# A change to a kernel

A Trainium2 kernel in Tile. Each change is traced through the code before it is run; then its result is given, and at the end why.

## The inputs

The reference program's inputs, by name, type and shape:

~~~text
L0_attn_hidden_states: float32 [1, 1024, 512]
L0_attn_wq: float32 [512, 6144]
L0_attn_wkv: float32 [512, 8256]
L0_attn_wo: float32 [4096, 512]
L0_ffn_W_gate: float32 [512, 8]
L0_ffn_b_gate: float32 [8]
L0_ffn_W_e: float32 [8, 512, 512]
L0_ffn_b_e: float32 [8, 512]
L1_attn_in_proj_w: float32 [10304, 512]
L1_attn_conv_weight: float32 [6144, 4]
L1_attn_conv_bias: float32 [6144]
L1_attn_dt_bias: float32 [64]
L1_attn_A_log: float32 [64]
L1_attn_D: float32 [64]
L1_attn_norm_weight: float32 [4096]
L1_attn_out_proj_w: float32 [512, 4096]
L1_ffn_W_up: float32 [512, 512]
L1_ffn_gate_w: float32 [4, 512]
L1_ffn_expert_bias: float32 [4]
L1_ffn_lora_A: float32 [4, 8, 512]
L1_ffn_lora_B: float32 [4, 512, 8]
~~~

## The kernel

This version passes the check below. Parts that the changes do not touch are left out, as marked.

~~~python
from contextlib import ExitStack
import concourse.bass as bass
import concourse.tile as tile
from concourse import mybir
from concourse.masks import (
    make_causal_mask,
    make_identity,
    make_lower_triangular,
    make_upper_triangular,
)
from concourse._compat import with_exitstack
F32 = mybir.dt.float32
BF16 = mybir.dt.bfloat16
I32 = mybir.dt.int32
U32 = mybir.dt.uint32
AF = mybir.ActivationFunctionType
ALU = mybir.AluOpType
AX = mybir.AxisListType
PSUM = bass.MemoryType.PSUM
P = 128
S = 1024
D = 512
NT = S // P
KT = D // P
EPS = 1e-5
AH = 32
ADN = 128
ADQ = 192
HG = 4
NE = 8
NS = 2 * S // P + NE - 1
NE1 = 4
RANK = 8
MH = 64
MP = 64
MN = 128
MG = 8
MI = MH * MP
HPG = MH // MG
NCH = S // P
class Tiles:
    def __init__(self, *steps):
        self.steps = steps
        self.under_way = []
        self.fed = 0
    def step(self, feed=True):
        for item in self.under_way:
            t, k = item
            if self.steps[k] is not None:
                self.steps[k](t)
            item[1] += 1
        if feed and self.fed < NT:
            self.steps[0](self.fed)
            self.under_way.append([self.fed, 1])
            self.fed += 1
        self.under_way = [i for i in self.under_way if i[1] < len(self.steps)]
    def flush(self):
        self.step()
        while self.under_way:
            self.step()
@with_exitstack
def macaron_kernel(
    ctx: ExitStack,
    tc: tile.TileContext,
    x_in: bass.AP,
# ... lines 66 to 84 left out
):
    nc = tc.nc
    const = ctx.enter_context(tc.tile_pool(name="const", bufs=1))
    wpool = ctx.enter_context(tc.tile_pool(name="wpool", bufs=4))
    lnp = ctx.enter_context(tc.tile_pool(name="lnp", bufs=2))
    pbig = ctx.enter_context(tc.tile_pool(name="pbig", bufs=2, space=PSUM))
    psml = ctx.enter_context(tc.tile_pool(name="psml", bufs=4, space=PSUM))
    dram = ctx.enter_context(tc.tile_pool(name="dram", bufs=1, space=bass.MemoryType.DRAM))
    rows = dram.tile([S, D], F32, tag="rows", name="rows")
    outs = dram.tile([NS * P, D], F32, tag="outs", name="outs")
    dram = ctx.enter_context(tc.tile_pool(name="dram", bufs=1, space=bass.MemoryType.DRAM))
    decay = [
        dram.tile([NCH // 2, 2, MH * P], F32, tag=f"decay{q}", name="decay")
        for q in range(2)
    ]
    x = const.tile([P, NT, D], F32, tag="x", name="x")
    hT = const.tile([P, KT, S], F32, tag="hT", name="hT")
    x_src = x_in.rearrange("(t p) d -> p t d", p=P)
    for t in range(NT):
        (nc.sync, nc.scalar)[t % 2].dma_start(x[:, t, :], x_src[:, t, :])
    ident = const.tile([P, P], F32, tag="ident", name="ident")
    make_identity(nc, ident)
    neg_half = const.tile([P, 1], F32, tag="neg_half", name="neg_half")
    nc.gpsimd.memset(neg_half, -0.5)
    ones = const.tile([P, P], F32, tag="ones", name="ones")
    nc.gpsimd.memset(ones, 1.0)
    rank8 = const.tile([P, NE], F32, tag="rank8", name="rank8")
    for e in range(NE):
        nc.gpsimd.memset(rank8[:, e : e + 1], float(NE - e))
    gate_w = const.tile([P, KT, NE], F32, tag="gate_w", name="gate_w")
    nc.scalar.dma_start(gate_w, w_gate.rearrange("(k p) e -> p k e", p=P))
    gate_b = const.tile([P, NE], F32, tag="gate_b", name="gate_b")
    nc.scalar.dma_start(gate_b, b_gate.partition_broadcast(P))
    lg = const.tile([P, NT, NE], F32, tag="lg", name="lg")
    slot = [
        const.tile([P, NT], U32, tag=f"slot{i}", name="slot_i") for i in range(2)
    ]
    def weights(src, name):
        w = wpool.tile([P, KT, D], F32, tag="w", name=name)
        nc.sync.dma_start(w, src.rearrange("(k p) c -> p k c", p=P))
        return w
    def rsqrt(dst, src, scale, eps, n):
        nc.vector.tensor_scalar(dst, src, scale, eps, ALU.mult, ALU.add)
        return nc.gpsimd.tensor_tensor(dst, dst, neg_half.to_broadcast([P, n]), ALU.pow)
    def transposes(src, n):
        ps = psml.tile([P, 512], F32, tag="ps", name="ps_tr")
        for i in range(n):
            nc.tensor.transpose(ps[:, i * P : (i + 1) * P], src(i), ident)
        return ps
    def normalize(t, keep=False, pin=False, own=None):
        st = lnp.tile([P, 6], F32, tag="st", name="ln_st")
        nc.vector.bn_stats(st, x[:, t, :])
        mv = lnp.tile([P, 2], F32, tag="mv", name="ln_mv")
        nc.vector.bn_aggr(mv, st)
        rs = lnp.tile([P, 1], F32, tag="rs", name="ln_rs")
# ... lines 140 to 142 left out
        if own is None:
            xn = lnp.tile([P, D], F32, tag="xn", name="ln_xn")
        else:
            xn = own.tile([P, D], F32, tag="own", name="xn_own")
# ... lines 147 to 150 left out
    def transpose_h(t):
        xn = normal.pop(t)
        ps = transposes(lambda i: xn[:, i * P : (i + 1) * P], KT)
        nc.scalar.copy(
            hT[:, :, t * P : (t + 1) * P], ps.rearrange("p (k c) -> p k c", k=KT)
        )
    normal = {}
    narrow = {}
    unit2 = const.tile([P, MP], F32, tag="unit2", name="unit2")
    halves = [const.tile([P, P], F32, tag=f"half{i}", name="halves") for i in range(2)]
# ... lines 161 to 164 left out
    def narrow_by_columns(t, w, n):
        ps = psml.tile([P, 512], F32, tag="ps", name="ps_nc")
        for k in range(KT):
            nc.tensor.matmul(
                ps[(k % 2) * MP : (k % 2) * MP + n, :P],
# ... lines 170 to 176 left out
        if n == MP:
            nc.scalar.copy(nt, ps[:, :P])
        else:
            for i in range(2):
                nc.scalar.copy(nt[i * MP : i * MP + n, :], ps[i * MP : i * MP + n, :P])
        narrow[t] = nt
    def narrow_by_rows(t, n):
        ps = psml.tile([P, 512], F32, tag="ps", name="ps_nr")
        nc.tensor.matmul(
            ps[:, :n], lhsT=narrow.pop(t), rhs=unit2[:, :n], start=True, stop=True
        )
        return ps
    def first_of_max(pool, lg, n, tag):
        tiles = lg.shape[1]
        full = [P, tiles, n]
        rk = rank8[:, NE - n : NE].unsqueeze(1).to_broadcast(full)
        m = pool.tile([P, tiles], F32, tag=f"{tag}m", name=f"{tag}_m")
        nc.vector.tensor_reduce(m, lg, AX.X, ALU.max)
        eq = pool.tile(full, F32, tag=f"{tag}eq", name=f"{tag}_eq")
        nc.vector.tensor_tensor(eq, lg, m.unsqueeze(2).to_broadcast(full), ALU.is_equal)
        nc.vector.tensor_tensor(eq, eq, rk, ALU.mult)
        first = pool.tile([P, tiles], F32, tag=f"{tag}f", name=f"{tag}_f")
        nc.vector.tensor_reduce(first, eq, AX.X, ALU.max)
        sel = pool.tile(full, F32, tag=f"{tag}sel", name=f"{tag}_sel")
        nc.vector.tensor_tensor(
            sel, rk, first.unsqueeze(2).to_broadcast(full), ALU.is_equal
        )
        return sel
    def project(ps, cols, w, c0, n, t0):
        for k in range(KT):
            nc.tensor.matmul(
                ps[:, cols : cols + n],
                lhsT=w[:, k, c0 : c0 + P],
                rhs=hT[:, k, t0 : t0 + n],
                start=(k == 0),
                stop=(k == KT - 1),
            )
    def tokens_times(ps, t, w, n, last=True):
        for k in range(KT):
            nc.tensor.matmul(
                ps[:, :n],
                lhsT=hT[:, k, t * P : (t + 1) * P],
                rhs=w[:, k, :n],
                start=(k == 0),
                stop=(last and k == KT - 1),
            )
    def products(mm, c11, c12, c21, c22):
        shape = list(c11.shape[1:])
        def bank(name):
            ps = psml.tile([P, 512], F32, tag="ps", name=name)
            return ps, ps if len(shape) == 1 else ps.rearrange(
                "p (a b) -> p a b", b=shape[-1]
            )
# ... lines 230 to 249 left out
    def gates(t):
        ps = narrow_by_rows(t, NE)
        nc.vector.tensor_tensor(lg[:, t, :], ps[:, :NE], gate_b, ALU.add)
    def gate_steps(own=None):
        return (
            lambda t: normalize(t, True, own=own),
            transpose_h,
            None,
            lambda t: narrow_by_columns(t, gate_w, NE),
            gates,
        )
    def expert_ffn(tag, before_rows, meanwhile, behind_weights=lambda: None):
        with tc.tile_pool(name=f"{tag}wa", bufs=1) as wap, tc.tile_pool(
            name=f"{tag}r", bufs=1
        ) as rp, tc.tile_pool(name=f"{tag}w", bufs=3) as wk:
            w_all = wap.tile([P, NE, KT, D], F32, tag="w_all", name="w_all")
            b_all = wap.tile([P, NE, D], F32, tag="b_all", name="b_all")
            for e in range(NE):
                nc.sync.dma_start(
                    w_all[:, e, :, :], w_e[e].rearrange("(k p) c -> p k c", p=P)
                )
                if e % 4 == 3:
                    for b in range(e - 3, e + 1):
                        nc.sync.dma_start(b_all[:, b, :], b_e[b].partition_broadcast(P))
            behind_weights()
            lanes = rp.tile([P, P], F32, tag="lanes", name="lanes")
            steps = rp.tile([P, NS + 1], F32, tag="steps", name="steps")
            counts = rp.tile([P, P], I32, tag="counts", name="counts")
            nc.gpsimd.iota(counts, pattern=[[1, P]], base=0, channel_multiplier=0)
            nc.gpsimd.tensor_copy(lanes, counts)
            nc.gpsimd.tensor_scalar(steps, lanes[:, : NS + 1], float(P), None, ALU.mult)
            lane = rp.tile([P, 1], F32, tag="lane", name="lane")
            lane_i = rp.tile([P, 1], I32, tag="lane_i", name="lane_i")
            nc.gpsimd.iota(lane_i, pattern=[[0, 1]], base=0, channel_multiplier=1)
            nc.gpsimd.tensor_copy(lane, lane_i)
            ones_b = rp.tile([P, P], BF16, tag="ones_b", name="ones_b")
            nc.gpsimd.tensor_copy(ones_b, ones)
            at_most = rp.tile([P, P], F32, tag="at_most", name="at_most")
            make_lower_triangular(nc, at_most, val=-1.0, diag=True)
            at_most_b = rp.tile([P, P], BF16, tag="at_most_b", name="at_most_b")
            nc.gpsimd.tensor_copy(at_most_b, at_most)
            by_e = [P, NE, NT]
            going_on = rp.tile(by_e, F32, tag="going_on", name="going_on")
            nc.gpsimd.memset(going_on, 1.0)
            nc.gpsimd.memset(going_on[:, :, 0:1], 0.0)
            before_rows()
            sel1 = first_of_max(rp, lg, NE, "a")
            rest = rp.tile([P, NT, NE], F32, tag="rest", name="rest")
            nc.vector.scalar_tensor_tensor(rest, sel1, -3e38, lg, ALU.mult, ALU.add)
            sel2 = first_of_max(rp, rest, NE, "b")
            both = rp.tile(by_e, BF16, tag="both", name="both")
            nc.vector.tensor_tensor(
                both.rearrange("p e t -> p t e"), sel1, sel2, ALU.add
            )
            sums = rp.tile(by_e, BF16, tag="sums", name="sums")
# ... lines 305 to 312 left out
            ps = psml.tile([P, 512], F32, tag="ps", name="ps_rank")
# ... lines 314 to 331 left out
            more = rp.tile(by_e, F32, tag="more", name="more")
# ... lines 333 to 338 left out
            nt = rp.tile([P, NE], F32, tag="nt", name="n_tiles")
            nc.vector.tensor_reduce(nt, more, AX.X, ALU.add)
            nc.vector.tensor_scalar(nt, nt, 1.0, None, ALU.max)
            ends = rp.tile([P, NE], F32, tag="ends", name="ends")
            nc.vector.tensor_tensor_scan(
                ends, ones[:, :NE], nt, 0.0, ALU.mult, ALU.add
            )
            base = rp.tile([P, NE], F32, tag="base", name="base")
            nc.vector.tensor_tensor(base, ends, nt, ALU.subtract)
            at = rp.tile([P, NT, NE], F32, tag="at", name="at")
            nc.vector.scalar_tensor_tensor(
# ... lines 350 to 356 left out
            pos = rp.tile([P, 2, NT], F32, tag="pos", name="pos")
            for i, sel in enumerate((sel1, sel2)):
                mine = rp.tile([P, NT, NE], F32, tag=f"mine{i}", name="mine")
# ... lines 360 to 363 left out
            past = rp.tile([P, n2, NS + 1], F32, tag="past", name="past_s")
            nc.vector.tensor_tensor(
                past,
                flat.unsqueeze(2).to_broadcast([P, n2, NS + 1]),
                steps.unsqueeze(1).to_broadcast([P, n2, NS + 1]),
                ALU.is_ge,
            )
            tile_of = rp.tile([P, n2], F32, tag="tile_of", name="tile_of")
            nc.vector.tensor_reduce(tile_of, past[:, :, 1:], AX.X, ALU.add)
            row_of = rp.tile([P, n2], F32, tag="row_of", name="row_of")
# ... lines 374 to 376 left out
            inn = rp.tile([P, n2, NS], F32, tag="inn", name="in_s")
            nc.vector.tensor_tensor(
                inn, past[:, :, :NS], past[:, :, 1:], ALU.subtract
            )
            what = rp.tile([P, n2, 2, NS], BF16, tag="what", name="what")
            nc.vector.tensor_tensor(
                what[:, :, 0, :].rearrange("p (i t) s -> p i t s", i=2),
                inn.rearrange("p (i t) s -> p i t s", i=2),
                lanes[:, :NT].unsqueeze(1).unsqueeze(3).to_broadcast([P, 2, NT, NS]),
                ALU.mult,
            )
            nc.vector.tensor_scalar(what[:, :, 1, :], inn, lane, None, ALU.mult)
            at_row = rp.tile([P, n2, P], BF16, tag="at_row", name="at_row")
            ps = psml.tile([P, 512], F32, tag="ps", name="ps_slot")
            for j in range(n2):
# ... lines 392 to 394 left out
                nc.tensor.matmul(
                    ps[:, : 2 * NS],
                    lhsT=at_row[:, j, :],
                    rhs=what[:, j, :, :].rearrange("p i s -> p (i s)"),
# ... lines 399 to 401 left out
            lane_of = rp.tile([P, NS], F32, tag="lane_of", name="lane_of")
            nc.vector.tensor_copy(lane_of, ps[:, NS : 2 * NS])
            token = rp.tile([P, NS], U32, tag="token", name="token")
            nc.vector.scalar_tensor_tensor(
                token, ps[:, :NS], float(P), lane_of, ALU.mult, ALU.add
            )
            gathered, turned = {}, {}
            def gather(s):
                xs = wk.tile([P, D], F32, tag="xs", name="xs")
                nc.gpsimd.indirect_dma_start(
                    out=xs,
                    out_offset=None,
                    in_=rows,
                    in_offset=bass.IndirectOffsetOnAxis(ap=token[:, s : s + 1], axis=0),
                    bounds_check=S - 1,
                    oob_is_err=True,
                )
                gathered[s] = xs
            def turn(s):
                xs = gathered.pop(s)
                ps = transposes(lambda i: xs[:, i * P : (i + 1) * P], KT)
                xt = wk.tile([P, KT, P], F32, tag="xt", name="xt_s")
                nc.scalar.copy(xt.rearrange("p k c -> p (k c)"), ps)
                turned[s] = xt
            for s in range(2):
                gather(s)
            past = rp.tile([P, NS, NE], F32, tag="past_e", name="past")
            nc.vector.tensor_tensor(
                past,
                ends.unsqueeze(1).to_broadcast([P, NS, NE]),
                lanes[:, :NS].unsqueeze(2).to_broadcast([P, NS, NE]),
                ALU.is_le,
            )
            of = rp.tile([P, NS], F32, tag="of", name="of_f")
            nc.vector.tensor_reduce(of, past, AX.X, ALU.add)
            nc.vector.tensor_scalar(of, of, float(NE - 1), None, ALU.min)
            of_i = rp.tile([P, NS], I32, tag="of_i", name="of_i")
            nc.vector.tensor_copy(of_i, of)
            for i in range(2):
                nc.vector.tensor_copy(slot[i], pos[:, i, :])
            turn(0)
            for s in range(NS):
                if s + 2 < NS:
                    gather(s + 2)
                if s + 1 < NS:
                    turn(s + 1)
                xt = turned.pop(s)
                low, high = max(0, s - (NS - NE)), min(s, NE - 1)
                ep = nc.tensor.value_load(of_i[0:1, s : s + 1], min_val=low, max_val=high)
                ev = nc.vector.value_load(of_i[0:1, s : s + 1], min_val=low, max_val=high)
                ps = psml.tile([P, 512], F32, tag="ps", name="ps_e")
                for k in range(KT):
                    nc.tensor.matmul(
                        ps,
                        lhsT=xt[:, k, :],
                        rhs=w_all[:, bass.ds(ep, 1), k, :].rearrange("p e c -> p (e c)"),
                        start=(k == 0),
                        stop=(k == KT - 1),
                    )
                y = wk.tile([P, D], F32, tag="y", name="y_e")
                nc.vector.tensor_tensor(
                    y,
                    ps,
                    b_all[:, bass.ds(ev, 1), :].rearrange("p e c -> p (e c)"),
                    ALU.add,
                )
                nc.scalar.activation(y, y, AF.Relu, scale=0.25)
                nc.scalar.dma_start(outs[s * P : (s + 1) * P, :], y)
                if s > 3 and s % 2 == 0 and meanwhile:
                    meanwhile.pop(0)()
    pairs = {}
    def collect(make):
        def f(t):
            pair = pairs[t] = make()
            for i in range(2):
                tc.keep_in_program_order(
                    nc.gpsimd.indirect_dma_start(
                        out=pair[:, i, :],
                        out_offset=None,
                        in_=outs,
                        in_offset=bass.IndirectOffsetOnAxis(
                            ap=slot[i][:, t : t + 1], axis=0
                        ),
                        bounds_check=NS * P - 1,
                        oob_is_err=True,
                    )
                )
        return f
    def add_pair(t):
        pair = pairs.pop(t)
        for i in range(2):
            nc.vector.tensor_tensor(x[:, t, :], x[:, t, :], pair[:, i, :], ALU.add)
        normalize(t, pin=True)
    class Lora:
        def __init__(self, pool):
            self.store = False
            self.pool = pool
            self.nz = NE1 * RANK
            self.lg_w = pool.tile([P, KT, self.nz + NE1], F32, tag="lg_w", name="lg_w")
            nc.scalar.dma_start(self.lg_w, lora_gate_t.rearrange("(k p) c -> p k c", p=P))
            self.lb_w = pool.tile([self.nz, D], F32, tag="lb_w", name="lb_w")
            nc.scalar.dma_start(self.lb_w, lora_b)
            self.ebias = pool.tile([P, NE1], F32, tag="ebias", name="ebias")
            nc.scalar.dma_start(self.ebias, exp_bias.partition_broadcast(P))
            self.masked, self.turned = {}, {}
        def load(self):
            self.w = weights(up_wt, "w_up")
        def gate(self, t):
            narrow_by_columns(t, self.lg_w, self.nz + NE1)
        def choose(self, t):
            nz = self.nz
            ps = narrow_by_rows(t, nz + NE1)
            lg = self.pool.tile([P, 1, NE1], F32, tag="lg", name="lg1")
            nc.vector.tensor_tensor(lg[:, 0, :], ps[:, nz : nz + NE1], self.ebias, ALU.add)
            sel = first_of_max(self.pool, lg, NE1, "a")
            zm = self.pool.tile([P, NE1, RANK], F32, tag=f"zm{t % 3}", name="zm")
# ... lines 518 to 524 left out
        def turn(self, t):
            nz = self.nz
            zm = self.masked.pop(t)
            pz = psml.tile([P, 512], F32, tag="ps", name="ps_zt")
            nc.tensor.transpose(pz[:nz, :P], zm.rearrange("p e r -> p (e r)"), ident)
            zt = self.pool.tile([nz, P], F32, tag=f"zt{t % 3}", name="zt")
            nc.scalar.copy(zt, pz[:nz, :P])
            self.turned[t] = zt
        def finish(self, t):
            ps = psml.tile([P, 512], F32, tag="ps", name="ps_up")
            tokens_times(ps, t, self.w, D, last=False)
            nc.tensor.matmul(ps, lhsT=self.turned.pop(t), rhs=self.lb_w, start=False, stop=True)
            nc.vector.scalar_tensor_tensor(
                x[:, t, :], ps, 0.5, x[:, t, :], ALU.mult, ALU.add
            )
            if self.store:
                nc.sync.dma_start(out[t * P : (t + 1) * P, :], x[:, t, :])
        def steps(self):
            return (
                normalize,
                transpose_h,
                None,
                self.gate,
                self.choose,
                self.turn,
                None,
                self.finish,
            )
    def sums(pool, a11, a12, a21, a22, name, later=None):
        n = a11.shape[-1]
        ss = pool.tile([P, 3, 2, n], F32, tag=name, name=name)
# ... lines 556 to 561 left out
        ):
            f = lambda c=c, a=a, b=b, op=op: nc.gpsimd.tensor_tensor(c, a, b, op)
            f() if later is None else later.append(f)
        return {1: a11, 2: a12, 3: s4, 4: a22, 5: s1, 6: s2, 7: a21}
    def load_heads(g):
        c0 = g * HG * ADN
        ld = {"wv": weights(wkv[:, AH * ADN + c0 : AH * ADN + c0 + 512], "w_v")}
        ld["wq"] = wqg = wpool.tile([P, KT, D], F32, tag="w", name="w_q")
        wq_h = wq.rearrange("(k p) (h c) -> p k h c", p=P, c=ADQ)
        for k in range(KT):
            nc.sync.dma_start(
                wqg[:, k, :].rearrange("p (h c) -> p h c", c=ADN),
                wq_h[:, k, g * HG : (g + 1) * HG, :ADN],
            )
        ld["wk"] = weights(wkv[:, c0 : c0 + 512], "w_k")
        ld["wo"] = weights(wo[c0 : c0 + 512, :], "w_o")
        return ld
    def left_of_heads(ld, pool, later=None):
        wqg, wkg = ld["wq"], ld["wk"]
        for half in (wqg[:, :2, :], wqg[:, 2:, :]):
            f = lambda w=half: nc.gpsimd.tensor_scalar(
                w, w, float(ADQ) ** -0.5, None, ALU.mult
            )
            f() if later is None else later.append(f)
        return sums(
            pool, wqg[:, :2, :], wqg[:, 2:, :], wkg[:, :2, :], wkg[:, 2:, :], "sqk", later
        )
    def attention(left, causal, first, after):
        with tc.tile_pool(name="a_v", bufs=2) as vp, tc.tile_pool(
            name="a_qk", bufs=2
        ) as qkp, tc.tile_pool(name="a_p", bufs=3) as pp, tc.tile_pool(
            name="a_pt", bufs=1
        ) as ptp, tc.tile_pool(name="a_o", bufs=5) as op, tc.tile_pool(
            name="a_s", bufs=5
        ) as sp, tc.tile_pool(name="a_c", bufs=1) as cp:
            state = {"pending": [], "out": []}
            v_first = vp.tile([P, NT, 512], F32, tag="v", name="v")
            def first_v(t):
                ps = psml.tile([P, 512], F32, tag="ps", name="ps_v")
                tokens_times(ps, t, first["wv"], 512)
                nc.scalar.copy(v_first[:, t, :], ps)
            def pair():
                both = pp.tile([P, S], F32, tag="pr", name="pair")
                return both.rearrange("p (i d) -> p i d", i=2)
            Tiles(collect(pair), None, None, add_pair, transpose_h, None, first_v).flush()
            b11, b12 = hT[:, :2, :512], hT[:, :2, 512:]
            b21, b22 = hT[:, 2:, :512], hT[:, 2:, 512:]
            tt = cp.tile([P, 3, 2, 512], F32, tag="tt", name="tt")
# ... lines 610 to 615 left out
            def scores(qT, kT, qt):
                n = (qt + 1) * P
                if n > 512:
                    ps = pbig.tile([P, S], F32, tag="pb", name="ps_s")
                else:
                    ps = psml.tile([P, 512], F32, tag="ps", name="ps_s")
                for j in range(0, n, 512):
                    m = min(512, n - j)
                    nc.tensor.matmul(
                        ps[:, j : j + m],
# ... lines 626 to 633 left out
                nm = sp.tile([P, 1], F32, tag="nm", name="nm")
                nc.vector.tensor_reduce(nm, ps[:, :n], AX.X, ALU.max, negate=True)
                pr = pp.tile([P, S], F32, tag="pr", name="pr")
                sm = sp.tile([P, 1], F32, tag="sm", name="sm")
# ... lines 638 to 641 left out
            def values(v, hh, pT, oT, qg):
                ps = psml.tile([P, 512], F32, tag="ps", name="ps_o")
# ... lines 644 to 654 left out
            def attend(pr, qt, v, hh, pT, oT, after_head):
                c = (qt % 4) * P
                for j in range(0, qt + 1, 4):
                    nb = min(4, qt + 1 - j)
                    ps = transposes(
                        lambda i: pr[:, (j + i) * P : (j + i + 1) * P], nb
                    )
                    dst = pT[:, j : j + nb, c : c + P]
                    src = ps[:, : nb * P].rearrange("p (b c) -> p b c", c=P)
                    if (qt + j // 4) % 2 == 0:
                        nc.vector.tensor_copy(dst, src)
                    else:
                        nc.scalar.copy(dst, src)
                if qt % 4 == 3:
                    values(v, hh, pT, oT, qt // 4)
                if after_head is not None:
                    after_head()
            def flush(depth):
                while len(state["pending"]) > depth:
                    attend(*state["pending"].pop(0))
            def project_out(w, heads, last):
                for t in range(NT):
                    ps = psml.tile([P, 512], F32, tag="ps", name="ps_wo")
# ... lines 678 to 688 left out
                if last:
                    after.flush()
            def right_out(w):
                b11, b12 = w[:, :2, :256], w[:, :2, 256:]
                b21, b22 = w[:, 2:, :256], w[:, 2:, 256:]
                ts = cp.tile([P, 3, 2, 256], F32, tag="sv", name="to")
                t1, t2, t4 = (ts[:, i, :, :] for i in range(3))
                for c, a, b in ((t1, b12, b11), (t2, b22, t1), (t4, b21, t2), (b12, b22, b12)):
                    nc.gpsimd.tensor_tensor(c, a, b, ALU.subtract)
                return {1: b11, 2: b21, 3: b22, 4: t4, 5: t1, 6: t2, 7: b12}
            def left_out(heads, r):
# ... lines 700 to 703 left out
                s1, s2 = (lnp.tile([P, D], F32, tag="xn", name="so") for _ in range(2))
                s4 = cp.tile([P, D], F32, tag="s4", name="so4")
# ... lines 706 to 715 left out
            def project_out_7(rt, lf, r):
                pa, pb, pc = (
                    psml.tile([P, 512], F32, tag="ps", name=f"ps_wo{i}").rearrange(
# ... lines 719 to 722 left out
                def mm(ps, i, first=False):
                    for j in range(2):
                        for k in range(2):
                            nc.tensor.matmul(
                                ps[:, j, :],
                                lhsT=lf[i][k][:, j * P : (j + 1) * P],
                                rhs=rt[i][:, k, :],
                                start=(first and j == 0 and k == 0),
                                stop=(k == 1),
                                skip_group_check=not (first and j == 0),
                            )
                def add(t0, c0, ps, js=slice(0, 2)):
                    to = x[:, t0 + 2 * r + js.start : t0 + 2 * r + js.stop, c0 : c0 + 256]
                    nc.vector.tensor_tensor(to, to, ps[:, js, :], ALU.add)
# ... lines 737 to 751 left out
            def queue_out(gr):
                def first_round():
                    project_out_7(gr["right_out"], lf[0], 0)
                    lf.append(left_out(gr["heads"], 1))
                lf = [left_out(gr["heads"], 0)]
                state["out"] = [
                    first_round,
                    lambda: project_out_7(gr["right_out"], lf[1], 1),
                ]
            def begin_group(g, old=None):
# ... lines 762 to 764 left out
                v = vp.tile([P, NT, 512], F32, tag="v", name="v")
# ... lines 766 to 775 left out
                for j in (0, 2):
                    def mm_v(ps, i, first, last, j=j):
                        for t in range(2):
                            for k in range(2):
                                nc.tensor.matmul(
                                    ps[:, t * 256 : (t + 1) * 256],
                                    lhsT=right[i][:, k, (j + t) * P : (j + t + 1) * P],
                                    rhs=left_v[i][:, k, :],
                                    start=(first and t == 0 and k == 0),
                                    stop=(last and k == 1),
                                    skip_group_check=not (first and t == 0),
                                )
                    products(
# ... lines 789 to 793 left out
                    )
                if old is not None:
                    old["right_out"] = right_out(old["wo"])
                return ld
            def begin_head(gr, g, hh):
                hd = {"gr": gr, "g": g, "hh": hh}
                hd["qT"] = qT = qkp.tile([P, S], F32, tag="qT", name="qT")
                hd["kT"] = kT = qkp.tile([P, S], F32, tag="kT", name="kT")
                def mm_qk(ps, i, first, last):
                    for k in range(2):
                        nc.tensor.matmul(
                            ps,
                            lhsT=gr["left"][i][:, k, hh * P : (hh + 1) * P],
                            rhs=right[i][:, k, :],
                            start=(first and k == 0),
                            stop=(last and k == 1),
                            skip_group_check=not first,
                        )
                products(mm_qk, qT[:, :512], qT[:, 512:], kT[:, :512], kT[:, 512:])
                hd["oT"] = oT = op.tile([P, S], F32, tag="oT", name="oT")
                gr["heads"].append(oT)
                return hd
            def query_tile(hd, qt, between=None):
                gr, g, hh = hd["gr"], hd["g"], hd["hh"]
                if qt % 4 == 0:
                    hd["pT"] = ptp.tile([P, qt + 4, 512], F32, tag=f"pT{qt}", name="pT")
                pr = scores(hd["qT"], hd["kT"], qt)
                done = None
                if hh == HG - 1 and qt == NT - 1:
                    if g == AH // HG - 1:
                        done = lambda: project_out(gr["wo"], gr["heads"], True)
                    else:
                        done = lambda: queue_out(gr)
                state["pending"].append((pr, qt, gr["v"], hh, hd["pT"], hd["oT"], done))
                if between is not None:
# ... lines 829 to 831 left out
            def begin(n):
                g, hh = n // HG, n % HG
                if hh == 0:
                    nxt["group"] = begin_group(g, nxt.get("group"))
                nxt["head"] = begin_head(nxt["group"], g, hh)
# ... lines 837 to 851 left out
    class Scan:
        def __init__(self, pool):
            nct = MI // P
            tile = lambda shape, name: pool.tile(shape, F32, tag=name, name=name)
            self.conv = tile([P, (MI + 2 * MG * MN) // P, 5], "conv")
            self.dsk = tile([P, nct], "dsk")
            self.nwt = tile([P, nct], "nwt")
            self.d_all = tile([P, nct, 2], "d_all")
            self.w_dt = tile([P, KT, MH], "w_dt")
            self.dtb = tile([P, MH], "dtb")
            self.av = tile([P, MH], "av")
        def load(self):
            self.nw_r = lnp.tile([P, D], F32, tag="xn", name="nw_r")[: MI // P, :P]
            for dst, src in (
                (self.av, a_log.partition_broadcast(P)),
                (self.dtb, dt_bias.partition_broadcast(P)),
                (self.d_all.rearrange("p c i -> p (c i)"), d_skip.partition_broadcast(P)),
                (self.w_dt, in_wt[:, 2 * MI + 2 * MG * MN :].rearrange("(k p) h -> p k h", p=P)),
                (self.nw_r, norm_w.rearrange("(c p) -> c p", p=P)),
                (self.conv, conv_p),
            ):
                nc.sync.dma_start(dst, src)
        def ready(self):
            nc.scalar.activation(self.av, self.av, AF.Exp)
            nc.gpsimd.tensor_scalar(self.av, self.av, -1.0, None, ALU.mult)
            for i in range(2):
                half = slice(i * MP, (i + 1) * MP)
                nc.gpsimd.tensor_copy(self.dsk[half, :], self.d_all[half, :, i])
        def turn(self):
            nct = MI // P
            ps = psml.tile([P, 512], F32, tag="ps", name="ps_nw")
            nc.tensor.transpose(ps[:, :nct], self.nw_r, ident[:nct, :nct])
            nc.scalar.copy(self.nwt, ps[:, :nct])
    def mamba(lora, par):
        conv, dsk, nwt, w_dt, dtb, av = par.conv, par.dsk, par.nwt, par.w_dt, par.dtb, par.av
        nct = MI // P
        with ExitStack() as ms:
            mc = ms.enter_context(tc.tile_pool(name="m_c", bufs=1))
            upper = mc.tile([P, P], F32, tag="upper", name="upper")
            make_upper_triangular(nc, upper, val=1.0, diag=True)
            after = mc.tile([P, P], F32, tag="after", name="after")
            make_lower_triangular(nc, after, val=1.0, diag=False)
            dtp = mc.tile([P, NCH, MH], F32, tag="dtp", name="dtp")
            erev = mc.tile([P, NCH, MH], F32, tag="erev", name="erev")
            etot = mc.tile([P, NCH, MH], F32, tag="etot", name="etot")
            eye8 = mc.tile([P, HPG, P], F32, tag="eye8", name="eye8")
            nc.vector.tensor_copy(eye8, ident.unsqueeze(1).to_broadcast([P, HPG, P]))
            bcp = ms.enter_context(tc.tile_pool(name="m_bc", bufs=2))
            bp = ms.enter_context(tc.tile_pool(name="m_b", bufs=1))
            with tc.tile_pool(name="m_dt", bufs=1) as dp, tc.tile_pool(
                name="m_pair", bufs=3
            ) as pairp:
                nh = NCH // 2
                full = [P, nh, MH]
                def pair():
                    return pairp.tile([P, 2, D], F32, tag="pair", name="pair")
                zs = [dp.tile(full, F32, tag=f"z{q}", name="dt_z") for q in range(2)]
                def steps_of_time(q):
                    z, ch = zs[q], slice(q * nh, (q + 1) * nh)
                    ez = dp.tile(full, F32, tag="ez", name="dt_e")
                    nc.vector.scalar_tensor_tensor(ez, z, -1.0, z, ALU.mult, ALU.min)
                    nc.scalar.activation(ez, ez, AF.Exp)
                    u = dp.tile(full, F32, tag="u", name="dt_u")
                    nc.vector.tensor_scalar(u, ez, 1.0, None, ALU.add)
                    lnu = dp.tile(full, F32, tag="lnu", name="dt_ln")
                    nc.scalar.activation(lnu, u, AF.Ln)
                    nc.vector.tensor_scalar(u, u, -1.0, None, ALU.add)
                    flat = dp.tile(full, F32, tag="flat", name="dt_flat")
# ... lines 920 to 928 left out
                    dta = dp.tile(full, F32, tag="dta", name="dta")
# ... lines 930 to 933 left out
                    ecum = dp.tile(full, F32, tag="ecum", name="ecum")
# ... lines 935 to 939 left out
                    ):
                        ps = psml.tile([P, 512], F32, tag="ps", name="ps_cum")
# ... lines 942 to 951 left out
                    da = dp.tile(full, F32, tag="da", name="da")
                    nc.scalar.activation(da, dta, AF.Exp)
                    dat = dp.tile([MH, nh, 2, P], F32, tag="dat", name="dat")
                    for i, src in ((0, da), (1, ecum)):
                        ps = psml.tile([P, 512], F32, tag="ps", name="ps_da")
# ... lines 957 to 964 left out
                    for i in range(2):
                        nc.sync.dma_start(
                            decay[q][:, i, :].rearrange("c (h l) -> h c l", l=P),
                            dat[:, :, i, :],
                        )
                def add_bias(t):
                    ps = narrow_by_rows(t, MH)
                    nc.vector.tensor_tensor(
                        zs[t // nh][:, t % nh, :], ps[:, :MH], dtb, ALU.add
                    )
                    if t % nh == nh - 1:
                        steps_of_time(t // nh)
                Tiles(
                    collect(pair),
                    None,
                    None,
                    add_pair,
                    *lora.steps()[1:],
                    normalize,
                    transpose_h,
                    None,
                    lambda t: narrow_by_columns(t, w_dt, MH),
                    add_bias,
                ).flush()
            half = S // 2
            w2 = ms.enter_context(tc.tile_pool(name="m_w2", bufs=2))
            ep = ms.enter_context(tc.tile_pool(name="m_e", bufs=2))
            heads = [P, HPG, MP]
            def as_heads(a):
                return a.rearrange("p (h d) -> p h d", d=MP)
            def load_group(g):
                gr = {"g": g, "state": None}
                gr["w_bc"] = w_bc = wpool.tile([P, KT, D], F32, tag="w", name="w_bc")
                for i in range(2):
                    b0 = 2 * MI + i * MG * MN + g * MN
                    nc.sync.dma_start(
                        w_bc[:, :, i * P : (i + 1) * P],
                        in_wt[:, b0 : b0 + P].rearrange("(k p) c -> p k c", p=P),
# ... lines 1003 to 1013 left out
                gr["hist"] = bcp.tile([P, 6, 3], F32, tag="hist", name="hist")
                return gr
            def conv_silu(ps, ct, dst, hist, first):
# ... lines 1017 to 1019 left out
                for s in (1, 2, 3):
# ... lines 1021 to 1027 left out
                    )
                    if not first:
                        nc.vector.scalar_tensor_tensor(
                            dst[:, :s],
# ... lines 1032 to 1040 left out
            def begin_unit(gr, hf):
                g = gr["g"]
                un = {"gr": gr, "hf": hf, "g": g, "last": (g, hf) == (MG - 1, 1)}
                un["bT"] = bp.tile([P, half], F32, tag="bT", name="bT")
                un["cT"] = bcp.tile([P, half], F32, tag="cT", name="cT")
                un["btok"] = bcp.tile([P, 4, P], F32, tag="btok", name="btok")
                un["gt"] = bcp.tile([P, 4, P], F32, tag="gt", name="gt")
                un["xc"] = bcp.tile([P, 4, half], F32, tag="xc", name="xc")
                un["xd"] = bcp.tile([P, 4, half], F32, tag="xd", name="xd")
                un["sg"] = bcp.tile([P, 4, half], F32, tag="sg", name="sg")
                return un
            def project_pair(un, j):
                gr, g, hf = un["gr"], un["g"], un["hf"]
                ps = pbig.tile([P, S], F32, tag="pb", name="ps_in")
# ... lines 1055 to 1064 left out
                for i in range(2):
                    if j == 0:
                        dst = (un["bT"], un["cT"])[i]
                        ct = nct + i * MG + g
                    else:
                        dst = un["xc"][:, 2 * (j - 1) + i, :]
                        ct = 4 * g + 2 * (j - 1) + i
# ... lines 1072 to 1086 left out
            def finish_bc(un):
                bT, cT = un["bT"], un["cT"]
                ps = transposes(lambda i: bT[:, i * P : (i + 1) * P], 4)
                nc.scalar.copy(un["btok"].rearrange("p c n -> p (c n)"), ps)
                ps = psml.tile([P, 512], F32, tag="ps", name="ps_bc")
# ... lines 1092 to 1102 left out
            def per_head(a, un, i):
                c, h0 = 4 * un["hf"] + i, un["g"] * HPG
                return a[:, c, h0 : h0 + HPG].unsqueeze(2).to_broadcast(heads)
            def prepare(un, i):
                c, h0 = 4 * un["hf"] + i, un["g"] * HPG
                tok = slice(i * P, (i + 1) * P)
                dd = ep.tile([P, 2, HPG * P], F32, tag="dd", name="dd")
                for q in range(2):
                    nc.sync.dma_start(
                        dd[:, q, :],
                        decay[un["hf"]][i, q, h0 * P : (h0 + HPG) * P].partition_broadcast(P),
                    )
                e = ep.tile([P, HPG, P], F32, tag="e", name="e_seg")
# ... lines 1116 to 1125 left out
                )
                ps = transposes(lambda k: un["xc"][:, k, tok], 4)
                xdt = w2.tile([P, D], F32, tag="xdt", name="xdt")
                nc.vector.tensor_tensor(
# ... lines 1130 to 1132 left out
                if c < NCH - 1:
                    xw = w2.tile([P, D], F32, tag="xw", name="xw")
# ... lines 1135 to 1138 left out
                if c > 0:
                    cs = ep.tile([P, HPG, P], F32, tag="cs", name="cs")
# ... lines 1141 to 1147 left out
            def scan(un, i, e, xdt, xw, cs):
# ... lines 1149 to 1151 left out
                py = psml.tile([P, 512], F32, tag="ps", name="ps_y")
                terms = [(xdt, e)] + ([(before, cs)] if before is not None else [])
                for n, (left, right) in enumerate(terms):
                    for h in range(HPG):
                        r0 = (h % 2) * MP
                        nc.tensor.matmul(
                            py[r0 : r0 + MP, (h // 2) * P : (h // 2 + 1) * P],
                            lhsT=left[:, h * MP : (h + 1) * MP],
                            rhs=right[:, h, :],
                            start=(n == 0 and h < 2),
                            stop=True,
                            skip_group_check=not (n == 0 and h < 2),
                        )
                y = w2.tile([P, 4, P], F32, tag="y", name="y_m")
# ... lines 1166 to 1168 left out
                sq = w2.tile([P, 4, P], F32, tag="sq", name="sq")
                nc.scalar.activation(sq, y, AF.Square)
                yg = w2.tile([P, 4, P], F32, tag="yg", name="yg")
                nc.vector.tensor_tensor(yg, y, un["sg"][:, :, tok], ALU.mult)
                if c < NCH - 1:
                    pst = psml.tile([P, 512], F32, tag="ps", name="ps_st")
# ... lines 1175 to 1177 left out
                    st = w2.tile([P, D], F32, tag="state", name="state")
                    if before is None:
                        nc.vector.tensor_copy(st, pst)
                    else:
                        nc.gpsimd.tensor_tensor(
                            as_heads(st), as_heads(before), per_head(etot, un, i), ALU.mult
# ... lines 1184 to 1186 left out
                n = 4
                if not un["last"]:
                    nc.gpsimd.tensor_tensor(sq[:, :2, :], sq[:, :2, :], sq[:, 2:, :], ALU.add)
                    nc.gpsimd.tensor_tensor(sq[:, 0, :], sq[:, 0, :], sq[:, 1, :], ALU.add)
                    n = 1
                return un, c, yg, sq, n
            def project_out(un, c, yg, sq, n):
                w_o = un["gr"]["w_o"]
                pss = psml.tile([P, 512], F32, tag="ps", name="ps_ss")
# ... lines 1196 to 1203 left out
                ss = w2.tile([P, 1], F32, tag="ss", name="ss")
                rsqrt(ss, pss[:, :1], 1.0 / D, EPS, 1)
                po = psml.tile([P, 512], F32, tag="ps", name="ps_out")
# ... lines 1207 to 1212 left out
                )
            after = Tiles(*lora.steps())
            units = [(g, hf) for g in range(MG) for hf in range(2)]
            gr = load_group(0)
            un = begin_unit(gr, 0)
            for j in range(5):
                project_pair(un, j)
                if j == 1:
                    finish_bc(un)
            ready = prepare(un, 0)
            plan = ((0, 1), (2,), (3,), (4,))
            for n, _ in enumerate(units):
# ... lines 1225 to 1230 left out
                for i in range(4):
                    done = scan(un, i, *ready)
                    if nxt is not None:
                        for j in plan[i]:
                            project_pair(nxt, j)
                        if i == 1:
                            finish_bc(nxt)
                    if i < 3:
                        ready = prepare(un, i + 1)
                    elif nxt is not None:
                        ready = prepare(nxt, 0)
                    project_out(*done)
                    if un["g"] == MG - 1:
# ... lines 1244 to 1246 left out
                        elif i == 3:
                            lora.load()
                            lora.store = True
                un = nxt
            after.flush()
    with tc.tile_pool(name="left", bufs=1) as left:
        first, later = {}, []
        causal = left.tile([P, P], F32, tag="causal", name="causal")
        make_causal_mask(nc, causal, mask_val=-1e30)
        def load_first():
            first.update(load_heads(0))
            first["left"] = left_of_heads(first, left, later)
        later.append(load_first)
        def gates_of_input():
            with tc.tile_pool(name="own", bufs=5) as own:
                Tiles(*gate_steps(own)).flush()
        expert_ffn("f0", gates_of_input, later)
        attention(left, causal, first, Tiles(*gate_steps()))
    with tc.tile_pool(name="lora", bufs=1) as lp:
        lora, par = Lora(lp), Scan(lp)
        expert_ffn("f1", lambda: None, [lora.load, par.ready, par.turn], par.load)
        mamba(lora, par)
def kernel(**inputs):
    import numpy as np
    import concourse.bacc as bacc
    from concourse.bass_utils import run_bass_kernel_spmd
    a = {k: np.asarray(v) for k, v in inputs.items()}
    n_conv = (MI + 2 * MG * MN) // P
    conv_p = np.concatenate(
        [a["L1_attn_conv_weight"], a["L1_attn_conv_bias"][:, None]], axis=1
    )
    laid = {
        "x": a["L0_attn_hidden_states"].reshape(S, D),
        "wq": a["L0_attn_wq"],
        "wkv": a["L0_attn_wkv"],
        "wo": a["L0_attn_wo"],
        "w_gate": a["L0_ffn_W_gate"],
        "b_gate": a["L0_ffn_b_gate"],
        "w_e": a["L0_ffn_W_e"],
        "b_e": a["L0_ffn_b_e"],
        "in_wt": a["L1_attn_in_proj_w"].T,
        "conv_p": conv_p.reshape(n_conv, P, 5).transpose(1, 0, 2),
        "dt_bias": a["L1_attn_dt_bias"],
        "a_log": a["L1_attn_A_log"],
        "d_skip": a["L1_attn_D"],
        "norm_w": a["L1_attn_norm_weight"],
        "out_wt": a["L1_attn_out_proj_w"].T,
        "up_wt": a["L1_ffn_W_up"].T,
        "lora_gate_t": np.concatenate(
            [a["L1_ffn_lora_A"].reshape(NE1 * RANK, D), a["L1_ffn_gate_w"]], axis=0
        ).T,
        "exp_bias": a["L1_ffn_expert_bias"],
        "lora_b": a["L1_ffn_lora_B"].transpose(0, 2, 1).reshape(NE1 * RANK, D),
    }
    nc = bacc.Bacc("TRN2", target_bir_lowering=False, num_devices=1)
    arrays, args = {}, []
    for name, value in laid.items():
        value = np.ascontiguousarray(value)
        arrays[f"in_{name}_dram"] = value
        args.append(
            nc.dram_tensor(
                f"in_{name}_dram", value.shape, mybir.dt.from_np(value.dtype), kind="ExternalInput"
            ).ap()
        )
    args.append(nc.dram_tensor("out_0_dram", (S, D), F32, kind="ExternalOutput").ap())
    with tile.TileContext(nc) as tc:
        macaron_kernel(tc, *args)
    r = run_bass_kernel_spmd(nc, [arrays], core_ids=[0])
    return r.results[0]["out_0_dram"].reshape(1, S, D)
~~~

## The check

Each version is built for the chip and then run in the instruction-level simulator with its race detector on. The run must end, and the outputs must be finite and agree with the reference within bounds. A version can fail by a data race, a semaphore race, a deadlock, NaN or inf, wrong values, a read of memory that it has not written, or a refusal by the build. The simulator fills memory that was never written with NaN and refuses most reads of bytes that still belong to an earlier tile. Tile gives a tile its slot at its first write; tiles of one tag take their slots in the order in which the code first writes them, while other ready work may be reordered; a deadlock over slots is found when the kernel is built.

## Change 1, to the kernel above

~~~diff
--- before.py
+++ after.py
@@ -29,6 +29,7 @@
 HG = 4
 NE = 8
 NS = 2 * S // P + NE - 1
+NS0 = 2 * S // P
 NE1 = 4
 RANK = 8
 MH = 64
@@ -261,7 +262,7 @@
     def expert_ffn(tag, before_rows, meanwhile, behind_weights=lambda: None):
         with tc.tile_pool(name=f"{tag}wa", bufs=1) as wap, tc.tile_pool(
             name=f"{tag}r", bufs=1
-        ) as rp, tc.tile_pool(name=f"{tag}w", bufs=3) as wk:
+        ) as rp, tc.tile_pool(name=f"{tag}m", bufs=5) as more_rows, tc.tile_pool(name=f"{tag}w", bufs=3) as wk:
             w_all = wap.tile([P, NE, KT, D], F32, tag="w_all", name="w_all")
             b_all = wap.tile([P, NE, D], F32, tag="b_all", name="b_all")
             for e in range(NE):
@@ -272,6 +273,10 @@
                     for b in range(e - 3, e + 1):
                         nc.sync.dma_start(b_all[:, b, :], b_e[b].partition_broadcast(P))
             behind_weights()
+            if tag == "f0":
+                nc.sync.dma_start(
+                    outs[NS0 * P :, :].rearrange("(s p) c -> p s c", p=P), x[:, : NS - NS0, :]
+                )
             lanes = rp.tile([P, P], F32, tag="lanes", name="lanes")
             steps = rp.tile([P, NS + 1], F32, tag="steps", name="steps")
             counts = rp.tile([P, P], I32, tag="counts", name="counts")
@@ -292,7 +297,7 @@
             going_on = rp.tile(by_e, F32, tag="going_on", name="going_on")
             nc.gpsimd.memset(going_on, 1.0)
             nc.gpsimd.memset(going_on[:, :, 0:1], 0.0)
-            before_rows()
+            before_rows(more_rows)
             sel1 = first_of_max(rp, lg, NE, "a")
             rest = rp.tile([P, NT, NE], F32, tag="rest", name="rest")
             nc.vector.scalar_tensor_tensor(rest, sel1, -3e38, lg, ALU.mult, ALU.add)
@@ -407,7 +412,10 @@
             )
             gathered, turned = {}, {}
             def gather(s):
-                xs = wk.tile([P, D], F32, tag="xs", name="xs")
+                if s < NS0 + 3:
+                    xs = wk.tile([P, D], F32, tag="xs", name="xs")
+                else:
+                    xs = more_rows.tile([P, D], F32, tag="own", name="xs_m")
                 nc.gpsimd.indirect_dma_start(
                     out=xs,
                     out_offset=None,
@@ -420,7 +428,10 @@
             def turn(s):
                 xs = gathered.pop(s)
                 ps = transposes(lambda i: xs[:, i * P : (i + 1) * P], KT)
-                xt = wk.tile([P, KT, P], F32, tag="xt", name="xt_s")
+                if s < NS0:
+                    xt = wk.tile([P, KT, P], F32, tag="xt", name="xt_s")
+                else:
+                    xt = xs.rearrange("p (k c) -> p k c", c=P)
                 nc.scalar.copy(xt.rearrange("p k c -> p (k c)"), ps)
                 turned[s] = xt
             for s in range(2):
@@ -440,9 +451,9 @@
             for i in range(2):
                 nc.vector.tensor_copy(slot[i], pos[:, i, :])
             turn(0)
-            for s in range(NS):
-                if s + 2 < NS:
-                    gather(s + 2)
+            n_i = rp.tile([P, 1], I32, tag="n_i", name="n_i")
+            nc.vector.tensor_copy(n_i, ends[:, NE - 1 :])
+            def slot_tile(s):
                 if s + 1 < NS:
                     turn(s + 1)
                 xt = turned.pop(s)
@@ -467,8 +478,25 @@
                 )
                 nc.scalar.activation(y, y, AF.Relu, scale=0.25)
                 nc.scalar.dma_start(outs[s * P : (s + 1) * P, :], y)
+            for s in range(NS0):
+                for i in range(s + 2, NS if s == NS0 - 2 else min(s + 3, NS)):
+                    if i not in gathered and i > 1:
+                        gather(i)
+                slot_tile(s)
                 if s > 3 and s % 2 == 0 and meanwhile:
                     meanwhile.pop(0)()
+            while meanwhile:
+                meanwhile.pop(0)()
+            with ExitStack() as more_tiles:
+                n = nc.values_load(
+                    n_i[0:1, :],
+                    engines=[mybir.EngineType.PE, mybir.EngineType.DVE, mybir.EngineType.Activation, mybir.EngineType.SP],
+                    min_val=NS0,
+                    max_val=NS,
+                )
+                for s in range(NS0, NS):
+                    more_tiles.enter_context(tc.If(n > s))
+                    slot_tile(s)
     pairs = {}
     def collect(make):
         def f(t):
@@ -1257,14 +1285,13 @@
             first.update(load_heads(0))
             first["left"] = left_of_heads(first, left, later)
         later.append(load_first)
-        def gates_of_input():
-            with tc.tile_pool(name="own", bufs=5) as own:
-                Tiles(*gate_steps(own)).flush()
+        def gates_of_input(own):
+            Tiles(*gate_steps(own)).flush()
         expert_ffn("f0", gates_of_input, later)
         attention(left, causal, first, Tiles(*gate_steps()))
     with tc.tile_pool(name="lora", bufs=1) as lp:
         lora, par = Lora(lp), Scan(lp)
-        expert_ffn("f1", lambda: None, [lora.load, par.ready, par.turn], par.load)
+        expert_ffn("f1", lambda own: None, [lora.load, par.ready, par.turn], par.load)
         mamba(lora, par)
 def kernel(**inputs):
     import numpy as np
~~~

### Trace

1. The hunks in order.
 - `NS0 = 2 * S // P` is 16. `NS` is 16 + 7 = 23.
 - A pool `more_rows` with `bufs=5` now lives for the whole of `expert_ffn`.
 - In `f0` only, a sync DMA copies `x[:, :7, :]` into `outs[2048:, :]`.
 - `before_rows` receives the pool. The tag `own` moves from an inner pool to `more_rows`.
 - `gather` uses `wk` tag `xs` for s < 19 and `more_rows` tag `own` from 19.
 - `turn` writes its result back into `xs` from s = 16.
 - `n_i` is a new [P, 1] I32 tile. The loop body becomes `slot_tile`.
 - Tiles 0 to 15 run always. The `meanwhile` list is drained. Tiles 16 to 22 sit in nested `tc.If(n > s)`.
 - The callers' signatures follow.

2. Copy into `outs`. The destination is rows 2048 to 2943, which is 7 × 128 rows, viewed as [128, 7, 512]. The source `x[:, :7, :]` is [128, 7, 512] out of 8 tiles. Both are F32, one side is DRAM and the other SBUF, so a plain copy on the sync queue is legal. `x` was loaded by the first DMAs, under that name. The later `nc.scalar.dma_start(outs[s * P ...], y)` overlaps these rows on another queue. The Trainium skill's DMA page says queues give no order between DMAs and only a completion wait does. Both accesses go through the tile `outs`, whose write-after-write Tile tracks and turns into such a wait. The same tracking covers the later writes of `x` in `add_pair`.

3. Are skipped rows of `outs` ever read? `collect` gathers by `slot`, and `slot` comes from `pos`, which points only into tiles that hold rows. A skipped tile has s ≥ n, past the last expert's end. In `f0` its rows hold copies of `x`, in `f1` older rows, all finite and unselected.

4. Bounds of n. `nt` is at least 1 per expert, and `ends[:, NE - 1 :]` is the total, shape [P, 1]. Two choices per token make 2048 rows. The sum of ceilings is at least 16, and with all eight at least 1 it is at most (2048 + 8 × 127) / 128 = 23.9, so 23. `min_val=16` and `max_val=23` hold. `n_i` is written by VectorE before `values_load`, from the finished scan. Inside the first branch s = 16 gives low = 1 and high = 7. At s = 22, low = high = 7, and n = 23 there. With every expert holding at least one tile, expert indices stay in these bounds.

5. The gather loop by hand. At s = 0, `range(2, 3)` gathers 2. At s = 7 it gathers 9. At s = 13 it gathers 15. At s = 14, `range(16, 23)` gathers 16 to 22. At s = 15, `range(17, 18)` finds 17 still in `gathered` and skips. Each of 0 to 22 is gathered once, with 0 and 1 coming from the earlier loop.

6. Do the seven gathers at s = 14 deadlock over slots? The tag `xs` has 3 slots. Tile 16 takes that of 13, whose `turn(13)` ran in `slot_tile(12)`. Tile 17 takes that of 14, turned in `slot_tile(13)`. Tile 18 needs that of 15, whose reader `turn(15)` stands in the code after `gather(18)`. That reader runs on TensorE and needs only gather 15, a PSUM slot and an `xt` slot. None of these waits on gather 18. GpSimd waits, TensorE goes on, and the slot frees. `turn(15)` lies outside every `If`, so the release does not hang on a condition.

7. Tag `own`. In `f0` the first use is through `normalize` by `own.tile`, eight tiles popped in `transpose_h`, all finished before the routing result. Tiles 19 to 22 are 4, fewer than 5 slots, and their earlier readers, the transposes among them, are unconditional. In `f1` nothing earlier uses the tag. `normalize` is partly left out, but its allocation is printed as [P, D] F32, the same shape as `xs_m`.

8. In-place turn. For s ≥ 16, `transposes` reads all four blocks of `xs` into one PSUM bank, then `nc.scalar.copy` writes `xs` from that bank. The copy depends on every transpose through `ps`, so no block is overwritten before it is read. `xs.rearrange("p (k c) -> p k c", c=P)` gives [P, 4, 128], and the copy flattens it back. ScalarE may read PSUM and write SBUF. `turned[16]` is made in `slot_tile(15)`, outside the branches. `turned[17]` is made in branch 16 and used in branch 17, which is nested in it, so the writer has always run.

9. Engines in the branches. `slot_tile` issues transposes, `value_load` and matmuls on TensorE, `value_load` and the add on VectorE, and the copy, the activation and the DMA on ScalarE. All three are in `engines`, SP too. GpSimd has nothing inside, because all gathers were hoisted to s = 14. That hoist closes the question of GpSimd lacking the register.

10. What of gathers 17 to 22 when a branch is not taken? Their DMAs have no reader then, and the memory is later reused by other pools. The release of each tile depends on all its accessors, the DMA included, and Tile emits every semaphore for its `If` blocks. No printed line bypasses it, as there is no `tile_critical` or hand-written wait.

11. `meanwhile`. The old loop could pop at s = 4, 6, ..., 22, ten times at most. The new one pops at 4 to 14, six times, then drains. In `f0`, `load_first` is first and appends the rest before the drain tests the list. In `f1` the three entries go at 4, 6 and 8. Their relative order is kept, and all run before the branches, so none becomes conditional.

12. Space in `f0`, per partition, 32-byte padding.
 - `const` 35616, `wpool` 32768, `lnp` 4288 for its printed tiles, making 72672.
 - The weights pool is 65536 + 16384 = 81920, giving 154592.
 - `rp` has about 15136 in printed tiles, giving 169728, and `wk` 3 × 6144 = 18432, giving 188160.
 - `left` has 512 + 12288 = 12800, giving 200960. `own` has 10240, giving 211200.
 The usable figure in the Trainium skill is about 208 KiB, 212992. Left-out lines keep the total from being certain. The old peak, with the inner pool open, already held the same 10240 bytes, so growth is only `n_i`, 32 bytes. In `f1`, 10240 bytes are new, but `left` (12800) is absent. The printed `Lora` tiles come to under 5 KiB and `Scan` to 3008 bytes, so `f1` stays below `f0`. A refusal needs under 32 bytes of slack.

13. Weighing. No certain fault was found. The riskiest new access is the conditional use and release of row tiles gathered outside the branches. It is closed by the gathers being complete in code at `NS if s == NS0 - 2` and by Tile's tracking of tile accessors. The remaining doubts are the treatment of seven nested branches and the 32 bytes. The forecast is that the version passes.

Verdict before the run: it passes the check (chance of passing: 73 in 100).

### Result

The version passed the check.

## Why change 1 passed

A near version deadlocked:

~~~text
DeadlockException: Deadlock detected!
Tile xt_s_1206 (needed by I-1200, BassTileConditionalBlock from kernel.py::483) is waiting for a slot of tag 'xt' of pool 'f0w' (bufs=3); only 2 of that tag's slots are held (by xt_s_1123, xt_s_1171), but this control-flow block can't start until as many are free as its body uses.
If the tiles on a line above must be live at the same time, raise bufs= for their tag or give some of them another tag.
  line 1332, in kernel: with tile.TileContext(nc) as tc:
~~~

From that version to this one:

~~~diff
--- before.py
+++ after.py
@@ -274,4 +274,8 @@
                         nc.sync.dma_start(b_all[:, b, :], b_e[b].partition_broadcast(P))
             behind_weights()
+            if tag == "f0":
+                nc.sync.dma_start(
+                    outs[NS0 * P :, :].rearrange("(s p) c -> p s c", p=P), x[:, : NS - NS0, :]
+                )
             lanes = rp.tile([P, P], F32, tag="lanes", name="lanes")
             steps = rp.tile([P, NS + 1], F32, tag="steps", name="steps")
@@ -425,5 +429,8 @@
                 xs = gathered.pop(s)
                 ps = transposes(lambda i: xs[:, i * P : (i + 1) * P], KT)
-                xt = wk.tile([P, KT, P], F32, tag="xt", name="xt_s")
+                if s < NS0:
+                    xt = wk.tile([P, KT, P], F32, tag="xt", name="xt_s")
+                else:
+                    xt = xs.rearrange("p (k c) -> p k c", c=P)
                 nc.scalar.copy(xt.rearrange("p k c -> p (k c)"), ps)
                 turned[s] = xt
@@ -484,5 +491,5 @@
                 n = nc.values_load(
                     n_i[0:1, :],
-                    engines=[mybir.EngineType.PE, mybir.EngineType.DVE, mybir.EngineType.Activation],
+                    engines=[mybir.EngineType.PE, mybir.EngineType.DVE, mybir.EngineType.Activation, mybir.EngineType.SP],
                     min_val=NS0,
                     max_val=NS,
~~~

The weak point is a slot needed inside `tc.If(n > s)`. The `xt` of tile 16 is made by `turn(s + 1)` in `slot_tile(15)`, before the first block, but its matmuls stand inside that block. A slot taken for it cannot be freed until the block runs.

The near version took `xt = wk.tile([P, KT, P], F32, tag="xt", name="xt_s")` for these tiles too, with `bufs=3`. The six turns of tiles 17 to 22 stand inside the blocks and each needed an `xt` slot there. Its message states the rule: a control-flow block "can't start until as many are free as its body uses", while two slots were held. The holders are likely the `xt` of tiles 16 and 17; the message does not map them.

Here `if s < NS0:` sends tiles 16 to 22 to `xt = xs.rearrange("p (k c) -> p k c", c=P)`. The slots of those `xs` were taken by the gathers issued at `s == NS0 - 2`, outside every block: three in `xs`, four in `own`. No body asks for an `xt` slot. The tiles that bodies still allocate, `y` and the `ps` ones, are not carried in from outside, so their slots come free beforehand. The overwrite in place is sound, because `nc.scalar.copy` reads `ps`, which all four transposes fill first.

On a chip. No chip run of this version is shown, and a pass in the simulator leaves that open.

The trace in hindsight. The forecast was right, but the deciding risk was not traced. Step 8 checked the in-place `xt` for data order only, and step 6 tested slots only for `xs` outside the blocks. No step asked how many slots a block's body needs before it starts; step 13 left "the treatment of seven nested branches" open and ranked another access as riskiest. The gather loop, the bounds 16 and 23 and the byte sums recount as given. The pass settles the nested blocks and the space doubt for the build, including the left-out lines in step 12.

To carry over. When tile work moves into a Tile conditional block, count for each tag the slots the body uses, at most the tag's `bufs`, against those free before the block, for nested blocks too, and treat a tile made outside but read inside as held. A body that writes into a tile whose slot was taken outside asks for none.
